# A change to a kernel

A Trainium2 kernel in raw Bass. Each change is traced through the code before it is run; then its result is given, and at the end why.

## The inputs

From the reference program:

~~~python
kernel_name = 'mk_adj_resnorm_d2_adj_r2_3b7705'
~~~

The reference program's inputs, by name, type and shape:

~~~text
x: float32 [4096, 256]
adj: int32 [4096, 4096]
L0_gnn_W_self: float32 [256, 256]
L0_gnn_b_self: float32 [256]
L0_gnn_W_nb: float32 [256, 256]
L0_gnn_b_nb: float32 [256]
L0_gnn_W_comb: float32 [512, 256]
L0_gnn_b_comb: float32 [256]
L1_gnn_WQ: float32 [256, 256]
L1_gnn_WK: float32 [256, 256]
L1_gnn_WV: float32 [256, 256]
L1_gnn_we: float32 [1, 32]
L1_gnn_be: float32 [1]
~~~

## The kernel

This version passes the check below. Parts that the changes do not touch are left out, as marked.

~~~python
from contextlib import ExitStack
import concourse.bass as bass
from concourse import mybir
ALU = mybir.AluOpType
ACT = mybir.ActivationFunctionType
F32 = mybir.dt.float32
F16 = mybir.dt.float16
I32 = mybir.dt.int32
U32 = mybir.dt.uint32
U16 = mybir.dt.uint16
BF16 = mybir.dt.bfloat16
AX_X = mybir.AxisListType.X
AX_XY = mybir.AxisListType.XY
P = 128
N = 4096
D = 256
HEADS = 8
HD = D // HEADS
TILES = N // P
# ... lines 20 to 26 left out
EB = 6
EDGES = EB * P
HALF = N // 2
SKIP = 2 * N
GT = 4
GROUPS = TILES // GT
GB = GT * EB
PT = 2
PAIRS = TILES // PT
PB = PT * EB
QW = D + HEADS
KVW = 2 * D
INFO = 2 + SLOTS
class At:
    def __init__(self, i, off, step=2):
        self.i, self.off, self.step = i, off, step
    def lin(self, a, b=0):
        c = a * self.off + b
        return c if self.i is None else self.i * (a * self.step) + c
    def back(self, n):
        return At(self.i, self.off - n, self.step)
def wait(eng, sem, value):
    if not isinstance(value, int) or value > 0:
        eng.wait_ge(sem, value)
def sparse_layer1(nc, g, dr):
    ctx = ExitStack()
    with ctx:
        def sb(name, shape, dt=F32):
            return ctx.enter_context(nc.sbuf_tensor(name, shape, dt))
# ... lines 56 to 62 stand in the diff
        found = sb("p1_found", [P, GT, CHUNKS, 8])
        rest = sb("p1_rest", [P, CHUNKS * 8])
        top = sb("p1_top", [P, GT, SLOTS])
        nz = sb("p1_nz", [P, GT, CHUNKS * 8], BF16)
# ... lines 67 to 71 left out
        sel = sb("p1_sel", [P, GT, EDGES], F16)
# ... lines 73 to 78 left out
        xg = sb("p1_xg", [P, GT, EB, D])
        xt = sb("p1_xt", [P, 2, GT, D])
        agg = sb("p1_agg", [P, GT, D])
        xaT = sb("p1_xaT", [P, 2, 2 * KC, P])
# ... lines 83 to 89 stand in the diff
        kv_sb = sb("p1_kv_sb", [P, GT, KVW])
        w_raw = xg[:, 0:2, :, :].rearrange("p a b d -> p (a b) d")[:, 0:10, :].rearrange("p (i c) d -> p i c d", c=KC)
        w_comb = x1[:, :, :]
        s_const, s_zero, s_wload, s_weload = sem("p1_const"), sem("p1_zero"), sem("p1_wload"), sem("p1_weload")
        s_wtr, s_wtc, s_fuse, s_fusec = sem("p1_wtr"), sem("p1_wtc"), sem("p1_fuse"), sem("p1_fusec")
        s_xgz = sem("p1_xgz")
# ... lines 96 to 98 left out
        s_mk, s_key, s_found, s_top = sem("p1_mk_ready"), sem("p1_key_ready"), sem("p1_found_ready"), sem("p1_top_ready")
        s_deg, s_start, s_rstd, s_info, s_sel = sem("p1_deg_ready"), sem("p1_start_ready"), sem("p1_rstd"), sem("p1_info_ready"), sem("p1_sel_ready")
        s_einfo, s_ix, s_colu, s_selT = sem("p1_einfo_ready"), sem("p1_index_steps"), sem("p1_colu_ready"), sem("p1_selT_ready")
        s_agg, s_aggsb, s_T, s_Tc, s_lin = sem("p1_agg_ready"), sem("p1_aggsb_ready"), sem("p1_T_ready"), sem("p1_T_copied"), sem("p1_lin_ready")
        s_y, s_ln, s_sqrt, s_x1 = sem("p1_y_ready"), sem("p1_ln_steps"), sem("p1_sqrt_ready"), sem("p1_x1_ready")
        s_x1T, s_x1Tc, s_qkv, s_qkvc = sem("p1_x1T_ready"), sem("p1_x1T_copied"), sem("p1_qkv_ready"), sem("p1_qkv_copied")
        s_slot, s_selps, s_x1store, s_tables, s_flag = sem("p1_slot_e_ready"), sem("p1_sel_transposed"), sem("p1_x1_stored"), sem("p1_tables_stored"), sem("p1_flag_steps")
# ... lines 106 to 120 left out
        with nc.Block() as block:
            def sp_group(sp, a):
                for k in range(GT):
                    wait(sp, s_mk, a.lin(GT, k + 1 - GT))
                    if a.i is not None:
                        hold(sp)
                    sp.dma_start(adjt[:, k, :], dr.adj[bass.ds(a.lin(GT * P, k * P), P), :]).then_inc(s_adj[k], 16)
# ... lines 128 to 134 left out
            def pool_group(pool, a):
                for k in range(GT):
                    if k == 0:
                        pool.wait_ge(s_colu, a.lin(1, 1))
                    wait(pool, s_agg, a.lin(GT, k + 1 - GT))
                    if a.i is not None:
                        hold(pool)
                    for b in range(EB):
                        pool.indirect_dma_start(out=xg[:, k, b, :], out_offset=None, in_=dr.x,
                                                in_offset=bass.IndirectOffsetOnAxis(ap=colu[:, a.off % 2, k * EB + b:k * EB + b + 1], axis=0),
                                                bounds_check=N - 1, oob_is_err=False).then_inc(s_gather[k], 16)
            @block.gpsimd
            def _(pool):
                g.constants(pool, s_const)
                pool.iota(col1[:, :], [[1, N]], base=1, channel_multiplier=0,
                          allow_small_or_imprecise_dtypes=True).then_inc(s_const, 1)
                pool.iota(info[:, :, 1], [[0, GT]], base=1, channel_multiplier=1,
                          allow_small_or_imprecise_dtypes=True).then_inc(s_const, 1)
                pool.wait_ge(s_wtr, 5)
                pool.wait_ge(s_fuse, 1)
                pool.memset(xg[:, :, :, :], 0.0).then_inc(s_xgz, 1)
                pool.wait_ge(s_xgz, 1)
                pool_group(pool, At(None, 0))
                with pool.Fori(0, (GROUPS - 2) // 2) as i:
# ... lines 159 to 164 stand in the diff
                act.activation(mk[:, k % 2, :], adjt[:, k, :], ACT.Sign).then_inc(s_mk, 1)
            def act_means(act, a):
                for k in range(GT):
                    act.wait_ge(s_agg, a.lin(GT, (k | 1) + 1))
                    if k == 0:
                        act.wait_ge(s_colu, a.lin(1, 1))
                        wait(act, s_x1, a.lin(GT, 0))
                    act.activation(agg[:, k, :], bank[k // 2][:, (k % 2) * D:(k % 2 + 1) * D], ACT.Copy,
                                   scale=rdeg[:, a.off % 2, k:k + 1]).then_inc(s_aggsb, 1)
            def act_operands(act, a, tiles):
                for k in tiles:
                    act.wait_ge(s_T, a.lin(GT, k + 1))
# ... lines 177 to 184 stand in the diff
                for j in range(2):
                    act.wait_ge(s_x1T, a.lin(2, j + 1))
                    act.activation(x1T[:, 2 * j:2 * j + 2, :, :].rearrange("p k c r -> p (k c r)"), bank[2 + j][:, :], ACT.Copy).then_inc(s_x1Tc, 1)
                if masks is not None:
                    act_mask(act, masks, 0)
                if a.i is not None or a.off > 0:
# ... lines 191 to 200 left out
                act.dma_start(dr.q.rearrange("(t p) d -> p t d", p=P)[:, bass.ds(a.lin(GT), GT), :], q_sb[:, :, :]).then_inc(s_tables, 16)
                act.dma_start(dr.kv.rearrange("(t p) d -> p t d", p=P)[:, bass.ds(a.lin(GT), GT), :], kv_sb[:, :, :]).then_inc(s_tables, 16)
# ... lines 203 to 206 left out
            def act_load_x(act, a):
                act.dma_start(xt[:, a.off % 2, :, :], dr.x.rearrange("(t p) d -> p t d", p=P)[:, bass.ds(a.lin(GT), GT), :]).then_inc(s_x[a.off % 2], 16)
            def act_step(act, a):
                after, here, last, before = group(a, 1), group(a, 0), group(a, -1), group(a, -2)
# ... lines 211 to 229 left out
            def _(act):
# ... lines 231 to 241 left out
                act.wait_ge(s_const, g.N_CONST)
# ... lines 243 to 249 left out
                act.wait_ge(s_x1store, 16 * GROUPS)
                act.wait_ge(s_tables, 32 * GROUPS)
            def pe_prep(pe):
                pe.wait_ge(s_const, g.N_CONST)
# ... lines 254 to 290 left out
            def pe_selT(pe, a):
                wait(pe, s_qkvc, a.lin(GT, -GT))
# ... lines 293 to 297 left out
            def pe_sums(pe, a, tiles):
                pe.wait_ge(s_selT, a.lin(3, 3))
                wait(pe, s_y, a.lin(GT, 0))
                for k in tiles:
                    pe.wait_ge(s_gather[k], a.lin(16 * EB, 16 * EB))
                    for b in range(EB):
                        last = pe.matmul(bank[k // 2][:, (k % 2) * D:(k % 2 + 1) * D], selT[:, k * EB + b, :], xg[:, k, b, :],
                                         start=(b == 0), stop=(b == EB - 1))
                    last.then_inc(s_agg, 1)
            def pe_layer(pe, a, after):
                wait(pe, s_qkvc, a.lin(GT, 0))
                pe.wait_ge(s_x[a.off % 2], x_count(a))
                for k in range(GT):
                    pe.wait_ge(s_aggsb, a.lin(GT, (k | 1) + 1))
                    wait(pe, s_Tc, a.lin(GT, k - 1))
                    for c in range(2 * KC):
                        src = xt[:, a.off % 2, k, :] if c < KC else agg[:, k, :]
                        last = pe.transpose(bank[2 + k % 2][:, c * P:(c + 1) * P], src[:, (c % KC) * P:(c % KC + 1) * P], g.ident[:, :])
                    last.then_inc(s_T, 1)
                    if k == 1 and after is not None:
                        pe_selT(pe, after)
                    if k >= 1:
                        pe_linear(pe, a, k - 1)
                pe_linear(pe, a, GT - 1)
# ... lines 322 to 329 left out
            def pe_second(pe, a):
                pe.wait_ge(s_Tc, a.lin(GT, GT))
                pe.wait_ge(s_selT, a.lin(3, 6) if a.i is not None else min(a.lin(3, 6), 3 * GROUPS))
                for k in range(GT):
                    pe.wait_ge(s_x1, a.lin(GT, k + 1))
                    for c in range(KC):
                        last = pe.transpose(bank[2 + k // 2][:, (k % 2) * D + c * P:(k % 2) * D + (c + 1) * P],
                                            x1[:, k, c * P:(c + 1) * P], g.ident[:, :])
                    if k % 2:
                        last.then_inc(s_x1T, 1)
                for k in range(GT):
                    pe.wait_ge(s_x1Tc, a.lin(2, k // 2 + 1))
                    wait(pe, s_qkvc, a.lin(GT, k - 1))
                    kvb, qb = bank[4 + 2 * (k % 2)], (bank[5] if k % 2 == 0 else bank[2])
                    for w, reg in ((3, kvb[:, 0:D]), (4, kvb[:, D:2 * D]), (2, qb[:, 0:D])):
                        for c in range(KC):
                            pe.matmul(reg, x1T[:, k, c, :], g.w_t[:, w, c, :], start=(c == 0), stop=(c == KC - 1))
                    for c in range(KC):
                        pe.matmul(qb[:, D:QW], x1T[:, k, c, :], g.w_en[:, c, :], start=(c == 0), stop=False)
# ... lines 349 to 354 stand in the diff
                    pe_starts(pe, here)
                if last is not None:
                    pe_sums(pe, last, (0, 1))
                if here is not None:
                    pe_info(pe, here)
                if last is not None:
                    pe_sums(pe, last, (2, 3))
                    pe_layer(pe, last, here)
# ... lines 363 to 370 left out
            def dve_prep(dve):
# ... lines 372 to 379 left out
                dve.tensor_copy(g.w_en[:, :, :].rearrange("p c h -> p (c h)"), bank[0][:, 0:KC * HEADS]).then_inc(s_fusec, 1)
                dve.tensor_scalar(g.be_row[:, :], g.ones[0:1, 0:HEADS], g.be_col[0:1, :], None, ALU.mult).then_inc(s_fusec, 1)
# ... lines 382 to 395 left out
            def dve_scan(dve, a, k):
                dve.wait_ge(s_mk, a.lin(GT, k + 1))
                if k > 0:
                    dve.wait_ge(s_found, a.lin(GT, k))
                dve.tensor_tensor(key[:, :], mk[:, k % 2, :], col1[:, :], ALU.mult).then_inc(s_key, 1)
# ... lines 401 to 412 left out
            def dve_index(dve, a):
# ... lines 414 to 422 left out
                dve.tensor_scalar(nz[:, :, :], found[:, :, :, :].rearrange("p t c j -> p t (c j)"), 0.0, None, ALU.is_gt).then_inc(s_ix, 1)
# ... lines 424 to 427 left out
                dve.tensor_reduce(deg, nz[:, :, :], AX_X, ALU.add).then_inc(s_ix, 1)
# ... lines 429 to 435 left out
                dve.tensor_scalar(info[:, :, 2:INFO], top[:, :, :], -(1.0 + HALF), None, ALU.add).then_inc(s_info, 1)
                dve.tensor_scalar(deg_half[:, :], deg, 0.5, None, ALU.subtract).then_inc(s_ix, 1)
# ... lines 438 to 444 left out
                dve.tensor_tensor(end, ps, deg_half[:, :], ALU.add).then_inc(s_ix, 1)
# ... lines 446 to 455 left out
                dve.tensor_tensor(slot_e[:, :], g.edge_no[:, :], e[:, :, 0], ALU.subtract).then_inc(s_slot, 1)
                dve.tensor_scalar(unused[:, :], e[:, :, 1], 0.0, float(SKIP), ALU.is_equal, ALU.mult)
                dve.wait_ge(s_slot, a.lin(1, 1))
                dve.tensor_tensor(slotm, g.iota_s[:, :].unsqueeze(1).to_broadcast([P, GB, SLOTS]),
                                  slot_e[:, :].unsqueeze(2).to_broadcast([P, GB, SLOTS]), ALU.is_equal).then_inc(s_ix, 1)
                dve.tensor_scalar(g.shift_all[:, bass.ds(a.lin(GB), GB)], slot_e[:, :], 0.0, SLOTS - 1.0, ALU.max, ALU.min)
                step(6)
                dve.tensor_tensor(cs[:, :, :], slotm, e[:, :, 2:INFO], ALU.mult).then_inc(s_ix, 1)
                step(7)
                dve.tensor_reduce(colr[:, :], cs[:, :, :], AX_X, ALU.add).then_inc(s_ix, 1)
                step(8)
                dve.scalar_tensor_tensor(colu[:, a.off % 2, :], colr[:, :], float(HALF), unused[:, :], ALU.add, ALU.add).then_inc(s_colu, 1)
                dve.wait_ge(s_colu, a.lin(1, 1))
                hold(dve)
                dve.tensor_copy(g.colu_all[:, bass.ds(a.lin(GB), GB)], colu[:, a.off % 2, :]).then_inc(s_ix, 1)
            def dve_tail(dve, a):
                for k in range(GT):
                    dve.wait_ge(s_lin, a.lin(GT, (k | 1) + 1))
                    dve.scalar_tensor_tensor(y[:, k, :], bank[k // 2][:, (k % 2) * D:(k % 2 + 1) * D], 0.0,
                                             xt[:, a.off % 2, k, :], ALU.max, ALU.add).then_inc(s_y, 1)
                for k in range(GT):
# ... lines 477 to 496 stand in the diff
                    dve_scan(dve, here, 0)
                    dve_scan(dve, here, 1)
                if before is not None:
                    dve_tail(dve, before)
                if here is not None:
                    dve_scan(dve, here, 2)
                    dve_scan(dve, here, 3)
                    if a.i is None and a.off == 0:
                        dve_prep(dve)
                    dve_index(dve, here)
            def dve_flag(dve):
# ... lines 508 to 515 left out
                dve.tensor_scalar(g.over[:, 6:7], g.over[:, 2:3], EDGES - 0.5, None, ALU.is_gt).then_inc(s_flag, 1)
                dve.wait_ge(s_flag, 2)
                dve.tensor_tensor(g.over[:, 7:8], g.over[:, 4:5], g.over[:, 5:6], ALU.add).then_inc(s_flag, 1)
                dve.wait_ge(s_flag, 3)
                dve.tensor_tensor(g.over[:, 3:4], g.over[:, 7:8], g.over[:, 6:7], ALU.add).then_inc(s_flag, 1)
                dve.wait_ge(s_flag, 5)
                dve.tensor_scalar(g.flag[:, :], bank[7][0:1, 0:1], 1.0, None, ALU.mult).then_inc(s_flag, 1)
                dve.wait_ge(s_flag, 6)
            @block.vector
            def _(dve):
                dve.wait_ge(s_const, g.N_CONST + 2)
                steps(dve, dve_step)
                dve_flag(dve)
def sparse_layer2(nc, g, dr, m):
    bank = g.bank
    hold = g.hold
    def ring(a, j):
# ... lines 533 to 539 stand in the diff
        sp.dma_start(m.qt[:, a.off % 2, :, :], dr.q.rearrange("(t p) d -> p t d", p=P)[:, bass.ds(a.lin(PT), PT), :]).then_inc(m.s_q[a.off % 2], 16)
    def sp_load_x1(sp, a):
        wait(sp, m.s_res, a.lin(PT, -PT))
        hold(sp)
        sp.dma_start(m.x1t[:, a.off % 2, :, :], dr.x1.rearrange("(t p) d -> p t d", p=P)[:, bass.ds(a.lin(PT), PT), :]).then_inc(m.s_x1[a.off % 2], 16)
    def sp_store(sp, a):
        sp.wait_ge(m.s_out, a.lin(PT, PT))
        hold(sp)
        sp.dma_start(dr.out.rearrange("(t p) d -> p t d", p=P)[:, bass.ds(a.lin(PT), PT), :], m.o_sb[:, :, :]).then_inc(m.s_store, 16)
# ... lines 549 to 551 left out
    def pool_gather(pool, a):
        half = a.off % 2
        pool.wait_ge(m.s_colu, a.lin(1, 1))
        wait(pool, m.s_prod, a.lin(PB // 2, -(PB // 2)))
        wait(pool, m.s_vw, a.lin(1, -1))
        hold(pool)
        for b in range(PB):
            pool.indirect_dma_start(out=m.kv[:, half, b, :], out_offset=None, in_=dr.kv,
                                    in_offset=bass.IndirectOffsetOnAxis(ap=m.colu[:, half, b:b + 1], axis=0),
                                    bounds_check=N - 1, oob_is_err=False).then_inc(m.s_gather[half], 16)
    def pool_weigh(pool, a):
        half = a.off % 2
        pool.wait_ge(m.s_w, a.lin(1, 1))
        wait(pool, m.s_o, a.lin(PT, 0))
        pool.tensor_tensor(m.vw[:, :, :].rearrange("p b (h d) -> p b h d", d=HD),
                           m.kv[:, half, :, D:KVW].rearrange("p b (h d) -> p b h d", d=HD),
                           m.w[:, :, :].unsqueeze(3).to_broadcast([P, PB, HEADS, HD]), ALU.mult).then_inc(m.s_vw, 1)
    def act_sel(act, a):
        act.wait_ge(m.s_sel, a.lin(2, 2))
        wait(act, m.s_qe, a.lin(PB // 2, 0))
        act.activation(m.sel32[:, :, :], m.sel[:, a.off % 2, :, :], ACT.Copy).then_inc(m.s_sel32, 1)
    def act_selT(act, a, j):
        act.wait_ge(m.s_selps, a.lin(2, j + 1))
        act.activation(m.selT[:, a.off % 2, EB * j:EB * (j + 1), :].rearrange("p b r -> p (b r)"),
                       bank[6][:, :].bitcast(F16)[:, 0:EB * P], ACT.Copy).then_inc(m.s_selT, 1)
    def act_exp(act, a):
        act.wait_ge(m.s_sm, a.lin(6, 3))
        act.activation(m.att[:, :, :], m.att[:, :, :], ACT.Exp).then_inc(m.s_exp, 1)
# ... lines 580 to 585 stand in the diff
        pe.wait_ge(m.s_q[half], count(a))
        for j in banks:
            wait(pe, m.s_prod, a.lin(PB // 2, j - 3))
            for b in (2 * j, 2 * j + 1):
                last = pe.matmul(bank[ring(a, j)][:, (b % 2) * D:(b % 2 + 1) * D],
                                 m.sel32[:, b // EB, (b % EB) * P:(b % EB + 1) * P], m.qt[:, half, b // EB, 0:D],
                                 start=True, stop=True)
            last.then_inc(m.s_qe, 1)
    def pe_scores(pe, a):
        pe.wait_ge(m.s_rhs, a.lin(1, 1))
        pe.wait_ge(m.s_selT, a.lin(2, 2))
        for t in range(PT):
            for b in range(EB):
                last = pe.matmul(bank[4][:, t * P:(t + 1) * P], m.selT[:, a.off % 2, t * EB + b, :],
                                 m.rhs[:, t * EB + b, :], start=(b == 0), stop=(b == EB - 1))
        last.then_inc(m.s_s, 1)
# ... lines 602 to 610 stand in the diff
        wait(pe, m.s_selT, a.lin(2, j))
        for b in range(EB):
            last = pe.transpose(bank[6][:, :].bitcast(F16)[:, b * P:(b + 1) * P],
                                m.sel[:, a.off % 2, j, b * P:(b + 1) * P], g.identh[:, :])
        last.then_inc(m.s_selps, 1)
    def pe_sum(pe, a, tiles):
        pe.wait_ge(m.s_vw, a.lin(1, 1))
        wait(pe, m.s_res, a.lin(PT, -PT))
# ... lines 619 to 623 left out
    def dve_indices(dve, a):
        half = a.off % 2
        dve.tensor_copy(m.colu[:, half, :], g.colu_all[:, bass.ds(a.lin(PB), PB)]).then_inc(m.s_colu, 1)
    def dve_sel(dve, a):
        half = a.off % 2
        wait(dve, m.s_selT, a.lin(2, -2))
# ... lines 630 to 637 left out
    def dve_products(dve, a):
        half = a.off % 2
        dve.wait_ge(m.s_gather[half], gathered(a))
        for j in range(PB // 2):
            dve.wait_ge(m.s_qe, a.lin(PB // 2, j + 1))
            dve.tensor_tensor(m.prod[:, 2 * j:2 * j + 2, :], bank[ring(a, j)][:, :].rearrange("p (b d) -> p b d", d=D),
                              m.kv[:, half, 2 * j:2 * j + 2, 0:D], ALU.mult).then_inc(m.s_prod, 1)
        dve.wait_ge(m.s_prod, a.lin(PB // 2, PB // 2))
        dve.tensor_reduce(m.se[:, :, :], m.prod[:, :, :].rearrange("p b (h d) -> p b h d", d=HD), AX_X, ALU.add).then_inc(m.s_se, 1)
        dve.wait_ge(m.s_se, a.lin(1, 1))
        dve.tensor_tensor(m.rhs[:, :, :].rearrange("p b (h s) -> p b h s", h=HEADS),
                          g.slot_all[:, bass.ds(a.lin(PB), PB), :].unsqueeze(2).to_broadcast([P, PB, HEADS, SLOTS]),
                          m.se[:, :, :].unsqueeze(3).to_broadcast([P, PB, HEADS, SLOTS]), ALU.mult).then_inc(m.s_rhs, 1)
        dve.tensor_tensor(m.em[:, :, :].rearrange("p t (h s) -> p t h s", h=HEADS),
                          m.past[:, bass.ds(a.lin(PT), PT), :].unsqueeze(2).to_broadcast([P, PT, HEADS, SLOTS]),
                          m.qt[:, half, :, D:QW].unsqueeze(3).to_broadcast([P, PT, HEADS, SLOTS]), ALU.add).then_inc(m.s_em, 1)
    def gathered(a):
        c = 16 * PB * (a.off // 2 + 1)
        return c if a.i is None else a.i * (16 * PB) + c
    def by_head(x):
        return x.rearrange("p t (h s) -> p t h s", h=HEADS)
    def over_slots(x):
        return x.unsqueeze(3).to_broadcast([P, PT, HEADS, SLOTS])
    def dve_exponent(dve, a):
        att = by_head(m.att[:, :, :])
        dve.wait_ge(m.s_s, a.lin(1, 1))
        dve.wait_ge(m.s_em, a.lin(1, 1))
        dve.tensor_tensor(m.att[:, :, :], bank[4][:, 0:PT * P].rearrange("p (t n) -> p t n", n=P), m.em[:, :, :], ALU.add).then_inc(m.s_sm, 1)
        dve.wait_ge(m.s_sm, a.lin(6, 1))
        dve.tensor_reduce(m.mx[:, 0, :, :], att, AX_X, ALU.max).then_inc(m.s_sm, 1)
        dve.wait_ge(m.s_sm, a.lin(6, 2))
        dve.tensor_tensor(att, att, over_slots(m.mx[:, 0, :, :]), ALU.subtract).then_inc(m.s_sm, 1)
    def dve_choice(dve, a):
        att = by_head(m.att[:, :, :])
        dve.wait_ge(m.s_exp, a.lin(1, 1))
        dve.tensor_reduce(m.mx[:, 1, :, :], att, AX_X, ALU.add).then_inc(m.s_sm, 1)
        dve.wait_ge(m.s_sm, a.lin(6, 4))
        dve.reciprocal(m.mx[:, 2, :, :], m.mx[:, 1, :, :]).then_inc(m.s_sm, 1)
        dve.wait_ge(m.s_sm, a.lin(6, 5))
        dve.tensor_tensor(att, att, over_slots(m.mx[:, 2, :, :]), ALU.mult).then_inc(m.s_sm, 1)
        dve.wait_ge(m.s_sm, a.lin(6, 6))
        dve.tensor_reduce(m.mx[:, 3, :, :], att, AX_X, ALU.max).then_inc(m.s_top, 1)
        dve.wait_ge(m.s_top, a.lin(3, 1))
        dve.tensor_tensor(by_head(m.top[:, :, :]), att, over_slots(m.mx[:, 3, :, :]), ALU.is_equal).then_inc(m.s_top, 1)
        dve.wait_ge(m.s_top, a.lin(3, 2))
# ... lines 683 to 705 stand in the diff
        dve.wait_ge(m.s_x1[half], count(a))
        wait(dve, m.s_out, a.lin(PT, 0))
        for k in range(PT):
            dve.scalar_tensor_tensor(m.y[:, k, :], sums(a)[:, k * D:(k + 1) * D], 1.0 / HEADS, m.x1t[:, half, k, :],
                                     ALU.mult, ALU.add).then_inc(m.s_res, 1)
# ... lines 711 to 713 left out
        last.then_inc(m.s_ln, 1)
    def dve_variance(dve, a):
        dve.wait_ge(m.s_ln, a.lin(3, 1))
        hold(dve)
        for k in range(PT):
            last = dve.bn_aggr(m.mv[:, k, :], m.stats[:, k, :])
# ... lines 720 to 732 stand in the diff
        return a.back(back)
    def sync(sp):
        def body(sp, a):
            if (b := there(a, -1)) is not None:
                sp_load_q(sp, b)
            if (b := there(a, 0)) is not None:
                sp_load_x1(sp, b)
            if (b := there(a, 2)) is not None:
                sp_store(sp, b)
        sp_load_q(sp, At(None, 0))
        for q in range(2):
            body(sp, At(None, q))
        with sp.Fori(0, (PAIRS - 4) // 2) as i:
            for half in range(2):
                body(sp, At(i, 2 + half))
        for q in range(PAIRS - 2, PAIRS + 2):
# ... lines 749 to 756 stand in the diff
                pool_weigh(pool, b)
            if (b := there(a, -1)) is not None:
                pool_gather(pool, b)
        for q in range(2):
            body(pool, At(None, q))
        with pool.Fori(0, (PAIRS - 4) // 2) as i:
            for half in range(2):
                body(pool, At(i, 2 + half))
        for q in range(PAIRS - 2, PAIRS + 1):
            body(pool, At(None, q))
    def scalar(act):
# ... lines 768 to 770 left out
        def body(act, a):
            if (b := there(a, -1)) is not None:
                act_sel(act, b)
                act_selT(act, b, 0)
            if (b := there(a, 0)) is not None:
                act_exp(act, b)
            if (b := there(a, -1)) is not None:
# ... lines 778 to 789 stand in the diff
            if (b := there(a, 1)) is not None:
                pe_sum(pe, b, (0,))
            if (b := there(a, 0)) is not None:
                pe_scores(pe, b)
            if (b := there(a, -1)) is not None:
                pe_selT(pe, b, 0)
            if (b := there(a, 1)) is not None:
                pe_sum(pe, b, (1,))
            if (b := there(a, -1)) is not None:
                pe_selT(pe, b, 1)
                pe_queries(pe, b, range(4))
            if (b := there(a, 0)) is not None:
                pe_hard(pe, b)
            if (b := there(a, -1)) is not None:
                pe_queries(pe, b, range(4, PB // 2))
# ... lines 805 to 809 left out
        with pe.Fori(0, (PAIRS - 5) // 2) as i:
            for half in range(2):
                body(pe, At(i, 3 + half))
        for q in range(3 + (PAIRS - 5) // 2 * 2, PAIRS + 1):
            body(pe, At(None, q))
    def vector(dve):
        dve.tensor_tensor(m.past[:, :, :], g.iota_s[:, :].unsqueeze(1).to_broadcast([P, TILES, SLOTS]),
                          g.deg_all[:, :].unsqueeze(2).to_broadcast([P, TILES, SLOTS]), ALU.is_ge).then_inc(m.s_past, 1)
# ... lines 818 to 826 stand in the diff
            if (b := there(a, -1)) is not None:
                dve_sel(dve, b)
            if (b := there(a, 2)) is not None:
                dve_norm(dve, b)
            if (b := there(a, 0)) is not None:
                dve_exponent(dve, b)
            if (b := there(a, 2)) is not None:
                dve_variance(dve, b)
# ... lines 835 to 841 stand in the diff
                dve_weights(dve, b)
        for q in range(3):
            body(dve, At(None, q))
        with dve.Fori(0, (PAIRS - 5) // 2) as i:
            for half in range(2):
                body(dve, At(i, 3 + half))
        for q in range(3 + (PAIRS - 5) // 2 * 2, PAIRS + 2):
            body(dve, At(None, q))
    return dict(sync=sync, gpsimd=gpsimd, scalar=scalar, tensor=tensor, vector=vector)
def dense_layers(nc, g, dr, m):
    def agg_sync(sp):
        sp.dma_start(m.x_all[:, :, :], dr.x.rearrange("(t p) d -> p t d", p=P)).then_inc(m.s_xall, 16)
        with sp.Fori(0, TILES) as t:
            sp.dma_start(m.adjt[:, :], dr.adj[bass.ds(t * P, P), :]).then_inc(m.s_adj, 16)
            sp.wait_ge(m.s_aggs, t + 1)
            g.hold(sp)
            sp.dma_start(dr.agg[bass.ds(t * P, P), :], m.agg_sb[:, :]).then_inc(m.s_aggst, 16)
            sp.wait_ge(m.s_aggst, t * 16 + 16)
            g.hold(sp)
    def agg_vector(dve):
        with dve.Fori(0, TILES) as t:
            dve.wait_ge(m.s_adj, t * 16 + 16)
            dve.tensor_scalar(m.mask[:, :], m.adjt[:, :], 0.0, None, ALU.is_gt).then_inc(m.s_mask, 1)
            dve.wait_ge(m.s_mask, t + 1)
            dve.tensor_reduce(m.deg[:, 0:1], m.mask[:, :], AX_X, ALU.add).then_inc(m.s_deg, 1)
# ... lines 867 to 869 left out
            dve.reciprocal(m.deg[:, 2:3], m.deg[:, 1:2]).then_inc(m.s_deg, 1)
# ... lines 871 to 876 left out
            dve.tensor_scalar(m.agg_sb[:, :], g.bank[4][:, 0:D], m.deg[:, 2:3], None, ALU.mult).then_inc(m.s_aggs, 1)
# ... lines 878 to 892 left out
    def tail_sync(sp):
        with sp.Fori(0, TILES) as t:
            sp.dma_start(m.xa[:, 0, :], dr.x[bass.ds(t * P, P), :]).then_inc(m.s_xa, 16)
            sp.dma_start(m.xa[:, 1, :], dr.agg[bass.ds(t * P, P), :]).then_inc(m.s_xa, 16)
            sp.wait_ge(m.s_x1, t + 1)
            g.hold(sp)
            sp.dma_start(dr.x1[bass.ds(t * P, P), :], m.x1[:, :]).then_inc(m.s_tst, 16)
            sp.wait_ge(m.s_qkvc, t * 2 + 2)
            g.hold(sp)
            sp.dma_start(dr.qT.rearrange("(c p) n -> p c n", p=P)[:, :, bass.ds(t * P, P)], m.qkT[:, 0:2, :]).then_inc(m.s_tst, 16)
            sp.dma_start(dr.kT.rearrange("(c p) n -> p c n", p=P)[:, :, bass.ds(t * P, P)], m.qkT[:, 2:4, :]).then_inc(m.s_tst, 16)
            sp.dma_start(dr.v[bass.ds(t * P, P), :], m.v_sb[:, :]).then_inc(m.s_tst, 16)
# ... lines 905 to 1029 left out
    def att_scalar(act):
        with act.Fori(0, HEADS) as h:
            with act.Fori(0, TILES) as t:
                n = h * TILES + t
                act.wait_ge(m.s_smx, n * 6 + 2)
                act.activation(m.sc[:, :], m.sc[:, :], ACT.Exp, bias=m.sm[:, 0:1], accum_out=m.sm[:, 1:2]).then_inc(m.s_exp, 1)
    def fin_sync(sp):
        with sp.Fori(0, TILES) as t:
            sp.dma_start(m.xa[:, 0, :], dr.x1[bass.ds(t * P, P), :]).then_inc(m.s_fl, 16)
            sp.dma_start(m.xa[:, 1, :], dr.att[bass.ds(t * P, P), :]).then_inc(m.s_fl, 16)
            sp.wait_ge(m.s_fy, t + 1)
            g.hold(sp)
            sp.dma_start(dr.out[bass.ds(t * P, P), :], m.x1[:, :]).then_inc(m.s_fst, 16)
            sp.wait_ge(m.s_fst, t * 16 + 16)
            g.hold(sp)
    def fin_vector(dve):
        with dve.Fori(0, TILES) as t:
            dve.wait_ge(m.s_fl, t * 32 + 32)
            dve.tensor_tensor(m.y[:, :], m.xa[:, 0, :], m.xa[:, 1, :], ALU.add).then_inc(m.s_fln, 1)
# ... lines 1049 to 1054 left out
            dve.tensor_scalar(m.st[:, 8:9], m.st[:, 7:8], EPS, None, ALU.add).then_inc(m.s_fln, 1)
            dve.wait_ge(m.s_fsq, t * 2 + 1)
            dve.reciprocal(m.st[:, 10:11], m.st[:, 9:10]).then_inc(m.s_fsq, 1)
            dve.wait_ge(m.s_fsq, t * 2 + 2)
            dve.tensor_scalar(m.x1[:, :], m.y[:, :], m.st[:, 6:7], m.st[:, 10:11], ALU.subtract, ALU.mult).then_inc(m.s_fy, 1)
# ... lines 1060 to 1084 left out
def gnn_kernel(nc, x, adj, W_self, b_self, W_nb, b_nb, W_comb, b_comb, WQ, WK, WV, we, be, out):
    ctx = ExitStack()
    with ctx:
# ... lines 1088 to 1091 left out
        dr.W_comb, dr.b_comb, dr.WQ, dr.WK, dr.WV, dr.we, dr.be, dr.out = W_comb, b_comb, WQ, WK, WV, we, be, out
        dr.x1, dr.q, dr.kv = dram("x1_d", [N, D]), dram("q_d", [N, QW]), dram("kv_d", [N, KVW])
        dr.agg, dr.qT, dr.kT, dr.v, dr.att = (dram("agg_d", [N, D]), dram("qT_d", [D, N]), dram("kT_d", [D, N]),
                                              dram("v_d", [N, D]), dram("att_d", [N, D]))
        def sb(stack, name, shape, dt=F32):
            return stack.enter_context(nc.sbuf_tensor(name, shape, dt))
        def sem(name):
            return ctx.enter_context(nc.semaphore(name))
        g = Names()
# ... lines 1101 to 1106 stand in the diff
        g.below = sb(ctx, "g_below", [P, P], F16)
        g.iota_e = sb(ctx, "g_iota_e", [P, EDGES], F16)
        g.iota_s = sb(ctx, "g_iota_s", [P, SLOTS])
        g.iota_r1 = sb(ctx, "g_iota_r1", [P, P])
        g.edge_no = sb(ctx, "g_edge_no", [P, GB])
        g.w_t = sb(ctx, "g_w_t", [P, 5, KC, D])
        g.w_fused = sb(ctx, "g_w_fused", [P, 2 * KC, D])
# ... lines 1114 to 1126 left out
        g.shift_all = sb(ctx, "g_shift_all", [P, TILES * EB], I32)
# ... lines 1128 to 1130 left out
        g.bank = [ctx.enter_context(nc.psum_tensor(f"bank{i}", [P, 512], F32)) for i in range(8)]
        g.held = {}
        def hold(eng):
            name = str(eng.engine)
            if name not in g.held:
                g.held[name] = ctx.enter_context(nc.semaphore(f"held{len(g.held)}"))
            eng.sem_inc(g.held[name], 1)
        g.hold = hold
        g.N_CONST = 15 + SLOTS
        def constants(pool, s_const):
            pool.memset(g.ident[:, :], 0.0).then_inc(s_const, 1)
# ... lines 1142 to 1148 stand in the diff
            pool.memset(g.we_heads[:, :, :], 0.0).then_inc(s_const, 1)
            pool.wait_ge(s_const, 7 + SLOTS)
            for eye in (g.ident, g.identb, g.identh):
                pool.affine_select(out=eye[:, :], in_=eye[:, :], compare_op=ALU.not_equal, fill=1.0, base=0,
                                   pattern=[[-1, P]], channel_multiplier=1).then_inc(s_const, 1)
            pool.affine_select(out=g.below[:, :], in_=g.below[:, :], compare_op=ALU.is_gt, fill=0.0, base=0,
                               pattern=[[1, P]], channel_multiplier=-1).then_inc(s_const, 1)
            loose = dict(allow_small_or_imprecise_dtypes=True)
            pool.iota(g.iota_e[:, :], [[1, EDGES]], base=0, channel_multiplier=0, **loose).then_inc(s_const, 1)
            pool.iota(g.iota_s[:, :], [[1, SLOTS]], base=0, channel_multiplier=0, **loose).then_inc(s_const, 1)
            pool.iota(g.iota_r1[:, :], [[1, P]], base=1, channel_multiplier=0, **loose).then_inc(s_const, 1)
            pool.iota(g.edge_no[:, :], [[0, GT], [P, EB]], base=0, channel_multiplier=1, **loose).then_inc(s_const, 1)
# ... lines 1161 to 1171 stand in the diff
            m.selT = sb(stack, "p2_selT", [P, 2, PB, P])
            m.prod = sb(stack, "p2_prod", [P, PB, D])
            m.se = sb(stack, "p2_se", [P, PB, HEADS])
            m.rhs = sb(stack, "p2_rhs", [P, PB, P])
            m.past = sb(stack, "p2_past", [P, TILES, SLOTS])
            m.em = sb(stack, "p2_em", [P, PT, P])
            m.att = sb(stack, "p2_att", [P, PT, P])
# ... lines 1179 to 1197 stand in the diff
        m.s_w = sem("p2_w")
        m.s_o = sem("p2_o")
        m.s_sel = sem("p2_sel")
# ... lines 1201 to 1203 left out
        m.s_sm = sem("p2_sm")
        m.s_exp = sem("p2_exp")
        m.s_ln = sem("p2_ln")
# ... lines 1207 to 1212 left out
        m.s_past = sem("p2_past")
        m.s_top = sem("p2_top")
        m.s_bits = sem("p2_bits")
        m.s_selps = sem("p2_selps")
        m.s_rstd = sem("p2_rstd")
# ... lines 1218 to 1226 stand in the diff
            d.agg_sb = sb(stack, "d_agg_sb", [P, D])
            d.xa = sb(stack, "d_xa", [P, 2, D])
            d.xaT = sb(stack, "d_xaT", [P, 2 * KC, P])
            d.y = sb(stack, "d_y", [P, D])
            d.st = sb(stack, "d_st", [P, 12])
            d.x1 = sb(stack, "d_x1", [P, D])
# ... lines 1233 to 1262 left out
        d.s_ln = sem("d_ln")
# ... lines 1264 to 1277 left out
        d.s_x1 = sem("d_x1")
# ... lines 1279 to 1324 left out
~~~

## The check

Each version is built for the chip and then run in the instruction-level simulator with its race detector on. The run must end, and the outputs must be finite and agree with the reference within bounds. A version can fail by a data race, a semaphore race, a deadlock, NaN or inf, wrong values, a read of memory that it has not written, or a refusal by the build. The simulator fills memory that was never written with NaN and refuses most reads of bytes that still belong to an earlier tile.

## Change 1, to the kernel above

~~~diff
--- before.py
+++ after.py
@@ -56,7 +56,7 @@
         def sem(name):
             return ctx.enter_context(nc.semaphore(name))
         bank = g.bank
-        adjt = sb("p1_adjt", [P, GT, N], I32)
+        adjt = g.adjt
         mk = sb("p1_mk", [P, 2, N], BF16)
         key = sb("p1_key", [P, N], U16)
         col1 = sb("p1_col1", [P, N], U16)
@@ -83,7 +83,7 @@
         y = agg
         stats = sb("p1_stats", [P, GT, 6])
         mv = sb("p1_mv", [P, GT, 2])
-        rs = sb("p1_rs", [P, 3, GT])
+        rs = sb("p1_rs", [P, 4, GT])
         x1 = sb("p1_x1", [P, GT, D])
         x1T = sb("p1_x1T", [P, GT, KC, P])
         q_sb = sb("p1_q_sb", [P, GT, QW])
@@ -159,6 +159,8 @@
                     for half in range(2):
                         pool_group(pool, At(i, half + 1))
                 pool_group(pool, At(None, GROUPS - 1))
+                pool.wait_ge(s_mk, TILES)
+                pool.memset(g.kv, 0.0).then_inc(s_xgz, 1)
             def act_mask(act, a, k):
                 act.wait_ge(s_adj[k], a.lin(16, 16))
                 wait(act, s_key, a.lin(GT, k - 1))
@@ -177,8 +179,12 @@
                     wait(act, s_lin, a.lin(GT, k - 1))
                     act.activation(xaT[:, k % 2, :, :].rearrange("p c r -> p (c r)"), bank[2 + k % 2][:, :], ACT.Copy).then_inc(s_Tc, 1)
             def act_second(act, a, masks=None):
-                act.wait_ge(s_ln, a.lin(4, 4))
+                act.wait_ge(s_ln, a.lin(5, 4))
                 act.activation(rs[:, 1, :], rs[:, 0, :], ACT.Sqrt).then_inc(s_sqrt, 1)
+                wait(act, s_x1store, a.lin(16, 0))
+                act.wait_ge(s_rstd, a.lin(1, 1))
+                for k in range(GT):
+                    act.activation(x1[:, k, :], y[:, k, :], ACT.Identity, scale=rs[:, 2, k:k + 1], bias=rs[:, 3, k:k + 1]).then_inc(s_x1, 1)
                 act.wait_ge(s_x1, a.lin(GT, GT))
                 hold(act)
                 act.dma_start(dr.x1.rearrange("(t p) d -> p t d", p=P)[:, bass.ds(a.lin(GT), GT), :], x1[:, :, :]).then_inc(s_x1store, 16)
@@ -349,6 +355,12 @@
                     pe.matmul(qb[:, D:QW], g.ones[:, :], g.be_row[:, :], start=False, stop=True).then_inc(s_qkv, 1)
             def pe_step(pe, a):
                 here, last, before = group(a, 0), group(a, -1), group(a, -2)
+                if here is None and last is not None:
+                    pe_sums(pe, last, (0, 1))
+                    pe_second(pe, before)
+                    pe_sums(pe, last, (2, 3))
+                    pe_layer(pe, last, None)
+                    return
                 if before is not None:
                     pe_second(pe, before)
                 if here is not None:
@@ -477,20 +489,18 @@
                     dve.wait_ge(s_y, a.lin(GT, k + 1))
                     last = dve.bn_stats(stats[:, k, :], y[:, k, :])
                 last.then_inc(s_ln, 1)
-                dve.wait_ge(s_ln, a.lin(4, 1))
+                dve.wait_ge(s_ln, a.lin(5, 1))
                 if a.i is not None:
                     hold(dve)
                 for k in range(GT):
                     last = dve.bn_aggr(mv[:, k, :], stats[:, k, :])
                 last.then_inc(s_ln, 1)
-                dve.wait_ge(s_ln, a.lin(4, 2))
+                dve.wait_ge(s_ln, a.lin(5, 2))
                 dve.tensor_scalar(rs[:, 0, :], mv[:, :, 1], EPS, None, ALU.add).then_inc(s_ln, 2)
                 dve.wait_ge(s_sqrt, a.lin(1, 1))
-                dve.reciprocal(rs[:, 2, :], rs[:, 1, :]).then_inc(s_rstd, 1)
-                dve.wait_ge(s_rstd, a.lin(1, 1))
-                wait(dve, s_x1store, a.lin(16, 0))
-                for k in range(GT):
-                    dve.tensor_scalar(x1[:, k, :], y[:, k, :], mv[:, k, 0:1], rs[:, 2, k:k + 1], ALU.subtract, ALU.mult).then_inc(s_x1, 1)
+                dve.reciprocal(rs[:, 2, :], rs[:, 1, :]).then_inc(s_ln, 1)
+                dve.wait_ge(s_ln, a.lin(5, 5))
+                dve.scalar_tensor_tensor(rs[:, 3, :], mv[:, :, 0], -1.0, rs[:, 2, :], ALU.mult, ALU.mult).then_inc(s_rstd, 1)
             def dve_step(dve, a):
                 here, before = group(a, 0), group(a, -2)
                 if here is not None:
@@ -533,7 +543,7 @@
         return (PB // 2 * (a.off % 2) + j) % 4
     def sums(a):
         return bank[5 + 2 * (a.off % 2)]
-    bits_of = bank[4][:, PT * P:PT * P + PB * 2 * HEADS]
+    bits_of = bank[4][:, PT * P:PT * P + PB * HEADS]
     def sp_load_q(sp, a):
         wait(sp, m.s_em, a.lin(1, -1))
         hold(sp)
@@ -580,6 +590,11 @@
     def act_sqrt(act, a):
         act.wait_ge(m.s_ln, a.lin(3, 3))
         act.activation(m.rs[:, 1, :], m.rs[:, 0, :], ACT.Sqrt).then_inc(m.s_sqrt, 1)
+    def act_apply(act, a):
+        wait(act, m.s_store, a.lin(16, 0))
+        act.wait_ge(m.s_rstd, a.lin(2, 2))
+        for k in range(PT):
+            act.activation(m.o_sb[:, k, :], m.y[:, k, :], ACT.Identity, scale=m.rs[:, 2, k:k + 1], bias=m.rs[:, 3, k:k + 1]).then_inc(m.s_out, 1)
     def pe_queries(pe, a, banks):
         half = a.off % 2
         pe.wait_ge(m.s_sel32, a.lin(1, 1))
@@ -602,9 +617,10 @@
     def pe_hard(pe, a):
         pe.wait_ge(m.s_hard, a.lin(1, 1))
         for b in range(PB):
-            last = pe.matmul(bits_of[:, b * 2 * HEADS:(b + 1) * 2 * HEADS],
-                             m.sel[:, a.off % 2, b // EB, (b % EB) * P:(b % EB + 1) * P],
-                             m.hard[:, b // EB, :], start=True, stop=True)
+            for n in range(2):
+                last = pe.matmul(bits_of[:, b * HEADS:(b + 1) * HEADS],
+                                 m.sel[:, a.off % 2, b // EB, (b % EB) * P:(b % EB + 1) * P],
+                                 m.hard[:, b // EB, :].rearrange("p (h n) -> p n h", n=2)[:, n, :], start=(n == 0), stop=(n == 1))
         last.then_inc(m.s_hg, 1)
     def pe_selT(pe, a, j):
         pe.wait_ge(m.s_sel, a.lin(2, 2))
@@ -683,23 +699,18 @@
         slots = m.top[:, :, :].rearrange("p t (h s) -> p (t h) s", s=SLOTS)
         dve.tensor_tensor(slots, slots, g.two_to[:, :].unsqueeze(1).to_broadcast([P, PT * HEADS, SLOTS]), ALU.mult).then_inc(m.s_top, 1)
         dve.wait_ge(m.s_top, a.lin(3, 3))
-        with nc.allow_low_precision("whole numbers up to 255"):
+        with nc.allow_low_precision("whole numbers of eight bits and their multiples of 256"):
             dve.tensor_reduce(m.hard[:, :, :], m.top[:, :, :].rearrange("p t (n s) -> p t n s", s=8), AX_X, ALU.add).then_inc(m.s_hard, 1)
     def dve_weights(dve, a):
         dve.wait_ge(m.s_hg, a.lin(1, 1))
-        bits = bits_of.rearrange("p (b h n) -> p b h n", h=HEADS, n=2)
-        dve.tensor_scalar(m.high[:, :, :], bits[:, :, :, 1], 256.0, None, ALU.mult).then_inc(m.s_bits, 1)
-        dve.wait_ge(m.s_bits, a.lin(4, 1))
-        dve.tensor_tensor(m.code[:, :, :], m.high[:, :, :], bits[:, :, :, 0], ALU.add).then_inc(m.s_bits, 1)
-        dve.wait_ge(m.s_bits, a.lin(4, 2))
+        dve.tensor_copy(m.code[:, :, :], bits_of.rearrange("p (b h) -> p b h", h=HEADS)).then_inc(m.s_bits, 1)
+        dve.wait_ge(m.s_bits, a.lin(2, 1))
         dve.tensor_tensor(m.code[:, :, :], m.code[:, :, :],
-                          g.shift_all[:, bass.ds(a.lin(PB), PB)].unsqueeze(2).to_broadcast([P, PB, HEADS]),
-                          ALU.logical_shift_right).then_inc(m.s_bits, 1)
-        dve.wait_ge(m.s_bits, a.lin(4, 3))
-        dve.tensor_scalar(m.code[:, :, :], m.code[:, :, :], 1, None, ALU.bitwise_and).then_inc(m.s_bits, 1)
+                          m.bit_of[:, bass.ds(a.lin(PB), PB)].unsqueeze(2).to_broadcast([P, PB, HEADS]),
+                          ALU.bitwise_and).then_inc(m.s_bits, 1)
         wait(dve, m.s_vw, a.lin(1, 0))
-        dve.wait_ge(m.s_bits, a.lin(4, 4))
-        dve.tensor_copy(m.w[:, :, :], m.code[:, :, :]).then_inc(m.s_w, 1)
+        dve.wait_ge(m.s_bits, a.lin(2, 2))
+        dve.tensor_scalar(m.w[:, :, :], m.code[:, :, :], 0.0, None, ALU.is_gt).then_inc(m.s_w, 1)
     def dve_norm(dve, a):
         half = a.off % 2
         dve.wait_ge(m.s_o, a.lin(PT, PT))
@@ -720,13 +731,11 @@
         last.then_inc(m.s_ln, 1)
         dve.wait_ge(m.s_ln, a.lin(3, 2))
         dve.tensor_scalar(m.rs[:, 0, :], m.mv[:, :, 1], EPS, None, ALU.add).then_inc(m.s_ln, 1)
-    def dve_apply(dve, a):
+    def dve_rstd(dve, a):
         dve.wait_ge(m.s_sqrt, a.lin(1, 1))
         dve.reciprocal(m.rs[:, 2, :], m.rs[:, 1, :]).then_inc(m.s_rstd, 1)
-        wait(dve, m.s_store, a.lin(16, 0))
-        dve.wait_ge(m.s_rstd, a.lin(1, 1))
-        for k in range(PT):
-            dve.tensor_scalar(m.o_sb[:, k, :], m.y[:, k, :], m.mv[:, k, 0:1], m.rs[:, 2, k:k + 1], ALU.subtract, ALU.mult).then_inc(m.s_out, 1)
+        dve.wait_ge(m.s_rstd, a.lin(2, 1))
+        dve.scalar_tensor_tensor(m.rs[:, 3, :], m.mv[:, :, 0], -1.0, m.rs[:, 2, :], ALU.mult, ALU.mult).then_inc(m.s_rstd, 1)
     def there(a, back):
         if a.i is None and not 0 <= a.off - back < PAIRS:
             return None
@@ -749,8 +758,6 @@
             body(sp, At(None, q))
         sp.wait_ge(m.s_store, 16 * PAIRS)
     def gpsimd(pool):
-        pool.memset(m.kv[:, :, :, :], 0.0).then_inc(m.s_kvz, 1)
-        pool.wait_ge(m.s_kvz, 1)
         pool_gather(pool, At(None, 0))
         def body(pool, a):
             if (b := there(a, 1)) is not None:
@@ -778,12 +785,13 @@
                 act_selT(act, b, 1)
             if (b := there(a, 2)) is not None:
                 act_sqrt(act, b)
-        for q in range(2):
+                act_apply(act, b)
+        for q in range(3):
             body(act, At(None, q))
-        with act.Fori(0, (PAIRS - 4) // 2) as i:
+        with act.Fori(0, (PAIRS - 5) // 2) as i:
             for half in range(2):
-                body(act, At(i, 2 + half))
-        for q in range(PAIRS - 2, PAIRS + 2):
+                body(act, At(i, 3 + half))
+        for q in range(3 + (PAIRS - 5) // 2 * 2, PAIRS + 2):
             body(act, At(None, q))
     def tensor(pe):
         def body(pe, a):
@@ -818,9 +826,11 @@
         dve_indices(dve, At(None, 0))
         dve_indices(dve, At(None, 1))
         dve_sel(dve, At(None, 0))
-        dve.wait_ge(m.s_past, 1)
+        dve.memset(m.one[:, :], 1).then_inc(m.s_past, 1)
+        dve.wait_ge(m.s_past, 2)
+        dve.tensor_tensor(m.bit_of[:, :], m.one[:, :].to_broadcast([P, TILES * EB]), g.shift_all[:, :], ALU.logical_shift_left).then_inc(m.s_past, 1)
         dve.tensor_scalar(m.past[:, :, :], m.past[:, :, :], -BIG, None, ALU.mult).then_inc(m.s_past, 1)
-        dve.wait_ge(m.s_past, 2)
+        dve.wait_ge(m.s_past, 4)
         def body(dve, a):
             if (b := there(a, 0)) is not None:
                 dve_products(dve, b)
@@ -835,7 +845,7 @@
             if (b := there(a, 0)) is not None:
                 dve_choice(dve, b)
             if (b := there(a, 2)) is not None:
-                dve_apply(dve, b)
+                dve_rstd(dve, b)
             if (b := there(a, -2)) is not None:
                 dve_indices(dve, b)
             if (b := there(a, 0)) is not None:
@@ -1101,6 +1111,9 @@
         g.ident = sb(ctx, "g_ident", [P, P])
         g.identb = sb(ctx, "g_identb", [P, P], BF16)
         g.identh = sb(ctx, "g_identh", [P, P], F16)
+        g.adjt = sb(ctx, "g_adjt", [P, GT, N], I32)
+        g.kv = (g.adjt[:, :, :].rearrange("p t n -> p (t n)")[:, 0:2 * PB * KVW].bitcast(F32)
+                .rearrange("p (h b c) -> p h b c", h=2, b=PB))
         g.two_to = sb(ctx, "g_two_to", [P, SLOTS])
         g.ones = sb(ctx, "g_ones", [1, P])
         g.ones_col = sb(ctx, "g_ones_col", [P, 1])
@@ -1142,7 +1155,7 @@
             pool.memset(g.identb[:, :], 0.0).then_inc(s_const, 1)
             pool.memset(g.identh[:, :], 0.0).then_inc(s_const, 1)
             for s in range(SLOTS):
-                pool.memset(g.two_to[:, s:s + 1], float(1 << (s % 8))).then_inc(s_const, 1)
+                pool.memset(g.two_to[:, s:s + 1], float(1 << s)).then_inc(s_const, 1)
             pool.memset(g.below[:, :], 1.0).then_inc(s_const, 1)
             pool.memset(g.ones[:, :], 1.0).then_inc(s_const, 1)
             pool.memset(g.ones_col[:, :], 1.0).then_inc(s_const, 1)
@@ -1161,11 +1174,11 @@
         g.constants = constants
         sparse_layer1(nc, g, dr)
         m = Names()
+        m.kv = g.kv
         with ExitStack() as stack:
             m.qt = sb(stack, "p2_qt", [P, 2, PT, QW])
             m.x1t = sb(stack, "p2_x1t", [P, 2, PT, D])
             m.colu = sb(stack, "p2_colu", [P, 2, PB], U32)
-            m.kv = sb(stack, "p2_kv", [P, 2, PB, KVW])
             m.vw = sb(stack, "p2_vw", [P, PB, D])
             m.sel = sb(stack, "p2_sel", [P, 2, PT, EDGES], F16)
             m.sel32 = sb(stack, "p2_sel32", [P, PT, EDGES])
@@ -1179,19 +1192,19 @@
             m.mx = sb(stack, "p2_mx", [P, 4, PT, HEADS])
             m.top = sb(stack, "p2_top", [P, PT, P])
             m.hard = sb(stack, "p2_hard", [P, PT, 2 * HEADS], F16)
-            m.high = sb(stack, "p2_high", [P, PB, HEADS])
+            m.bit_of = sb(stack, "p2_bit_of", [P, TILES * EB], I32)
+            m.one = sb(stack, "p2_one", [P, 1], I32)
             m.code = sb(stack, "p2_code", [P, PB, HEADS], I32)
             m.w = sb(stack, "p2_w", [P, PB, HEADS])
             m.y = sb(stack, "p2_y", [P, PT, D])
             m.stats = sb(stack, "p2_stats", [P, PT, 6])
             m.mv = sb(stack, "p2_mv", [P, PT, 2])
-            m.rs = sb(stack, "p2_rs", [P, 3, PT])
+            m.rs = sb(stack, "p2_rs", [P, 4, PT])
             m.o_sb = sb(stack, "p2_o_sb", [P, PT, D])
         m.s_em = sem("p2_em")
         m.s_res = sem("p2_res")
         m.s_out = sem("p2_out")
         m.s_store = sem("p2_store")
-        m.s_kvz = sem("p2_kvz")
         m.s_colu = sem("p2_colu")
         m.s_prod = sem("p2_prod")
         m.s_vw = sem("p2_vw")
@@ -1218,9 +1231,9 @@
         m.s_q, m.s_x1, m.s_gather = ([ctx.enter_context(nc.semaphore(f"p2_{n}{half}")) for half in range(2)]
                                      for n in ("s_q", "s_x1", "s_gather"))
         d = Names()
+        d.adjt = g.adjt[:, 0, :]
+        d.x_all = g.adjt[:, 1:3, :].rearrange("p t n -> p (t n)").bitcast(F32).rearrange("p (t d) -> p t d", d=D)
         with ExitStack() as stack:
-            d.x_all = sb(stack, "d_x_all", [P, TILES, D])
-            d.adjt = sb(stack, "d_adjt", [P, N], I32)
             d.mask = sb(stack, "d_mask", [P, N], BF16)
             d.maskT = sb(stack, "d_maskT", [P, TILES, P])
             d.deg = sb(stack, "d_deg", [P, 4])
~~~

### Trace

1. Inventory, in diff order.
- Layer 1 `adjt` becomes `g.adjt`; `rs` grows to four rows.
- Pool ends layer 1 with `wait_ge(s_mk, TILES)` and a memset of `g.kv`.
- `act_second` waits `s_ln` at `lin(5,4)` and writes `x1` itself with Identity, scale `rs[:,2]`, bias `rs[:,3]`.
- `pe_step` gets a branch for the step with `here is None`.
- `dve_tail` counts `s_ln` by 5 and ends with `rs[:,3]`.
- Layer 2: `bits_of` halves, `act_apply` is new, `pe_hard` accumulates two matmuls, and `dve_weights` tests a mask from `m.bit_of`.
- `dve_apply` becomes `dve_rstd`, `s_kvz` goes, and the ACT loop is resplit.
- `two_to` holds `1 << s`. `g.kv`, `d.adjt` and `d.x_all` are views of `g.adjt`.

2. Views. `g.adjt` has 4*4096 = 16384 words per partition. `g.kv` takes 2*12*512 = 12288 words and splits into h=2, b=12, c=512. `d.adjt` is row 0. `d.x_all` is rows 1 and 2, 8192 words = 32*256. The element size stays 4 bytes, so each bitcast keeps its shape.

3. Space. Layer 1 gains 16 bytes. Layer 2 trades 48 KiB for 64 KiB. Its printed tiles otherwise come to about 80 KB, while layer 1 beside the same `g.adjt` already holds mk 16, key 8, col1 8, xg 24, xt 8, kv_sb 8, sel 6 KiB and more. Dense grows by 16 KiB net; its other tiles are left out, so that total cannot be formed.

4. Does the memset of `g.kv` hit a live mask or load? `s_mk` rises once per tile, 32 in all, and `wait_ge(s_mk, TILES)` needs all 32. Each mask waited for its `s_adj[k]`, so loads and ACT reads are both over.

5. Is that memset ordered before the first gather, now that the `s_kvz` wait is gone? The gather is a DMA, which queue order alone would not cover. The memset lies in layer 1's `nc.Block`, and the gather comes after it and after `m.s_colu`, incremented by DVE in the next phase. Layer 2 tiles reuse layer 1 addresses across engines (a DMA into `m.qt`, for example) with no printed semaphore between them, so the block end has to order completed engine work; the DMAs are awaited explicitly (`s_x1store`, `s_tables`). This closes on that boundary, the least visible line of the change.

6. Layer 1 counts. Group 0: bn_stats 1, bn_aggr 2, tensor_scalar +2 = 4, reciprocal 5. ACT waits 4, DVE waits 1, 2, 5. Group 1 waits 6, 7, 9, 10. The last group (7) waits 36, 37, 39, 40. The fifth increment comes only after `s_sqrt`, so it cannot satisfy ACT's wait early. `s_rstd` is one per group and ACT waits `lin(1,1)`.

7. Layer 1 reuse. `x1` is written after `wait(act, s_x1store, a.lin(16, 0))`. PE's reads of the earlier `x1`, and of `w_comb` in the same bytes, precede its `pe_layer(a)`, which leads through `s_lin`, `s_y` and `s_ln` to this write. `y` is `agg`: ACT waits its own `s_x1` before `act_means` overwrites it. DVE rewrites `rs[:,2]` and `rs[:,3]` only after the next `s_sqrt`, which ACT issues after waiting `s_x1` for all four tiles. Closed.

8. New PE branch, at step 8: last = 7, before = 6. Can the early sums wait for something behind `pe_second(6)`? They need `s_selT` 24, `s_y` 28 and the gathers. The old `pe_second(6)` already waited `min(24, 24)` of `s_selT`. `s_y` 28 comes from group 6's linear in the prior PE step. Gathers need `s_colu` 8, from DVE's prior step. None needs `s_x1` of group 6. Banks: sums use 0 and 1, `pe_second` uses 2 to 6. `act_means` reads bank 0 only after both of its tiles are summed. At step 9 last is None, so the ordinary path runs.

9. Layer 2 code bits. Low bytes sum to at most 255, high bytes to at most 65280, below fp16's 65504 and with eight significant bits. In `pe_hard`, n=0 has start and n=1 adds to the same eight columns immediately after. By the Trainium skill's PSUM page, a `first_mm` clears bits over the whole bank and quadrants, but not data. The scores in columns 0..255 are finished, and each pair completes before the next start. Columns 256..351 fit the bank. The index h*2+n matches the reduce over `(n s)`.

10. Mask. `m.one` is memset before `wait_ge(m.s_past, 2)`; DVE alone increments it, and both earlier instructions are needed for 2. `1 << shift`, shift 0..15, is integer and exact, and `g.shift_all` was filled by DVE in layer 1. `wait_ge(4)` precedes any use of `bit_of`. The PSUM sum, at most 65535, is copied to int32 exactly. `bitwise_and` takes two int32 operands, and `is_gt` 0.0 gives 0 or 1. `s_bits` counts two per pair: waits 1, 2, then 3, 4, and 31, 32 at the last. A register wait before an unheld `tensor_copy` already stood at `m.w`, so none of the forms used is new there.

11. Layer 2 norm. `s_rstd` is two per pair; DVE waits the odd value, ACT the even one. `dve_norm` waits `s_out` at `lin(PT, 0)` before rewriting `y`, which also covers `rs` rows 2 and 3. `o_sb` is guarded by `s_store`. For a cycle: pair j is applied in ACT body j+2 after exp(j+2). DVE's `dve_rstd(j)` follows `dve_choice(j+2)`, which needs only that exp. `dve_norm(j+1)` is in body j+3. SP's store(j) follows loads needing em(j+1) and res(j), both earlier. No cycle.

12. ACT loop: PAIRS = 16, so q = 0..2, then five trips of q = 3..12, then 13..17. The old run also covered 0..17. Offsets 3 and 4 keep parity, and back 2 gives 1 and 2. The first looped pair waits `s_store` 16, the last pair of all 16*15 = 240.

13. Operands. ACT Identity takes [P,1] scale and bias, and x*r + (-m*r) equals the old normalisation up to rounding. Pool touches only SBUF. `rs[:,3]` reads `mv` after the aggr wait.

14. Weighing. No printed line gives a fault. The riskiest access is the gather into `g.kv` after the unawaited memset, closed by the block boundary; the unseen dense space total is the smaller doubt. The forecast is a pass.

Verdict before the run: it passes the check (chance of passing: 82 in 100).

### Result

The version passed the check.

## Why change 1 passed

A near version was refused by the build:

~~~text
AssertionError: scalar_tensor_tensor: in0 and in1 cannot both be in PSUM; an instruction reads at most one non-scalar input from PSUM (copy one to SBUF first)
  line 1304, in either: fast[part](eng)
  line 852, in vector: body(dve, At(None, q))
  line 850, in body: dve_weights(dve, b)
  line 704, in dve_weights: dve.scalar_tensor_tensor(m.code[:, :, :], bits[:, :, :, 1], 256.0, bits[:, :, :, 0], ALU.mult, ALU.add).then_inc(m.s_bits, 1)
~~~

From that version to this one (the hunks that bear on the fault; 3 others are left out):

~~~diff
--- before.py
+++ after.py
@@ -544,5 +544,5 @@
     def sums(a):
         return bank[5 + 2 * (a.off % 2)]
-    bits_of = bank[4][:, PT * P:PT * P + PB * 2 * HEADS]
+    bits_of = bank[4][:, PT * P:PT * P + PB * HEADS]
     def sp_load_q(sp, a):
         wait(sp, m.s_em, a.lin(1, -1))
@@ -618,7 +618,8 @@
         pe.wait_ge(m.s_hard, a.lin(1, 1))
         for b in range(PB):
-            last = pe.matmul(bits_of[:, b * 2 * HEADS:(b + 1) * 2 * HEADS],
-                             m.sel[:, a.off % 2, b // EB, (b % EB) * P:(b % EB + 1) * P],
-                             m.hard[:, b // EB, :], start=True, stop=True)
+            for n in range(2):
+                last = pe.matmul(bits_of[:, b * HEADS:(b + 1) * HEADS],
+                                 m.sel[:, a.off % 2, b // EB, (b % EB) * P:(b % EB + 1) * P],
+                                 m.hard[:, b // EB, :].rearrange("p (h n) -> p n h", n=2)[:, n, :], start=(n == 0), stop=(n == 1))
         last.then_inc(m.s_hg, 1)
     def pe_selT(pe, a, j):
@@ -697,10 +700,9 @@
         dve.tensor_tensor(slots, slots, g.two_to[:, :].unsqueeze(1).to_broadcast([P, PT * HEADS, SLOTS]), ALU.mult).then_inc(m.s_top, 1)
         dve.wait_ge(m.s_top, a.lin(3, 3))
-        with nc.allow_low_precision("whole numbers up to 255"):
+        with nc.allow_low_precision("whole numbers of eight bits and their multiples of 256"):
             dve.tensor_reduce(m.hard[:, :, :], m.top[:, :, :].rearrange("p t (n s) -> p t n s", s=8), AX_X, ALU.add).then_inc(m.s_hard, 1)
     def dve_weights(dve, a):
         dve.wait_ge(m.s_hg, a.lin(1, 1))
-        bits = bits_of.rearrange("p (b h n) -> p b h n", h=HEADS, n=2)
-        dve.scalar_tensor_tensor(m.code[:, :, :], bits[:, :, :, 1], 256.0, bits[:, :, :, 0], ALU.mult, ALU.add).then_inc(m.s_bits, 1)
+        dve.tensor_copy(m.code[:, :, :], bits_of.rearrange("p (b h) -> p b h", h=HEADS)).then_inc(m.s_bits, 1)
         dve.wait_ge(m.s_bits, a.lin(2, 1))
         dve.tensor_tensor(m.code[:, :, :], m.code[:, :, :],
@@ -1154,5 +1156,5 @@
             pool.memset(g.identh[:, :], 0.0).then_inc(s_const, 1)
             for s in range(SLOTS):
-                pool.memset(g.two_to[:, s:s + 1], float(1 << (s % 8))).then_inc(s_const, 1)
+                pool.memset(g.two_to[:, s:s + 1], float(1 << s)).then_inc(s_const, 1)
             pool.memset(g.below[:, :], 1.0).then_inc(s_const, 1)
             pool.memset(g.ones[:, :], 1.0).then_inc(s_const, 1)
~~~

The place most likely to break is the joining of the two bytes of the hard mask. In the near version, `scalar_tensor_tensor` took `bits[:, :, :, 1]` and `bits[:, :, :, 0]`, both views of `bank[4]`. The build refused it: "in0 and in1 cannot both be in PSUM". The message states the deciding rule. The Trainium skill's PSUM page agrees: a VectorE instruction may take one PSUM tensor input, and a second is read as zeros with no error.

The kernel before the change kept to this by first writing `m.high` to SBUF, then adding one PSUM operand.

This version moves the sum to the PE. `two_to` holds `float(1 << s)`, so the high half of `m.hard` already carries the factor 256. `pe_hard` adds the halves with `start=(n == 0)`. DVE then reads one PSUM operand in `dve.tensor_copy(m.code[:, :, :], ...)`.

The values hold. The high half is at most 65280, eight significant bits, so it fits F16. The sum is at most 65535, exact in fp32. Each start/stop pair is adjacent, so the next start's clearing of bits cannot break an open sum. The region is 12 * 8 = 96 columns, 256 to 351 of 512.

Three other hunks of the near diff are left out. The message names only the `scalar_tensor_tensor` line in `dve_weights`, whose replacement is shown.

The trace in hindsight. Step 9 decided it: F16 range, adjacent accumulation pairs and column range all recount correctly. Step 10 follows the single-source copy into `m.code` but never counts PSUM inputs, and step 13's operand check omits them too, so the rule that refused the near version was not tested. Step 3's "about 80 KB" for the printed layer 2 tiles recounts to about 75 KB, which does not alter its conclusion. Step 3 left the dense total open because tiles are left out; the accepted build settles that it fits. Step 5 rested on an inferred ordering at the block end; the pass settles it for the simulator only, and on a chip it is not run.

To carry over. When a VectorE instruction that combines matmul results is fused or rewritten, count its tensor inputs in PSUM: at most one is allowed. If the sum moves to the PE, check the operand's dtype range and that each start/stop group closes before the next start in that bank.
